# A change to a kernel

A Trainium2 kernel in Tile for eight cores. Each change is traced through the code before it is run; then its result is given, and at the end why.

## The inputs

From the reference program:

~~~python
kernel_name = 'mk_decoder_postln_d1_seqx_r4_5496be'
~~~

The reference program's inputs, by name, type and shape, before any split over the cores:

~~~text
x: bfloat16 [8, 112, 512]
ctx_1024: bfloat16 [8, 375, 256]
L0_attn_wq: bfloat16 [512, 512]
L0_attn_wk: bfloat16 [512, 512]
L0_attn_wv: bfloat16 [512, 512]
L0_attn_wo: bfloat16 [512, 512]
L0_xattn_Wq: bfloat16 [512, 2048]
L0_xattn_Wk: bfloat16 [256, 2048]
L0_xattn_Wv: bfloat16 [256, 2048]
L0_xattn_Wo: bfloat16 [2048, 512]
L0_xattn_gq: bfloat16 [128]
L0_xattn_gk: bfloat16 [128]
L0_ffn_gate_w: bfloat16 [8, 512]
L0_ffn_gate_bias: bfloat16 [8]
L0_ffn_shared_gw: bfloat16 [1408, 512]
L0_ffn_shared_dw: bfloat16 [512, 704]
L0_ffn_up_w: bfloat16 [8, 704, 512]
L0_ffn_down_w: bfloat16 [8, 512, 352]
~~~

## The kernel

This version passes the check below.

~~~python
from contextlib import ExitStack
import concourse.bass as bass
import concourse.tile as tile
from concourse import mybir
from concourse.replica_groups import get_cc_xor_peer_info, get_hbm_peer
F32 = mybir.dt.float32
BF = mybir.dt.bfloat16
U32 = mybir.dt.uint32
ALU = mybir.AluOpType
ACTF = mybir.ActivationFunctionType
AX = mybir.AxisListType
ENG = mybir.EngineType
T = 112
D = 512
H = 16
HD = 32
XD = 128
KV = 375
CD = 256
E_ = 8
EH = 4
HID = 352
HS = 704
KT = [(0, 128), (128, 128), (256, 119)]
NEG = -1.0e30
MESH = ("core_a", "core_b", "hbm")
def input_shard_spec():
    return {
        "x": (MESH, None, None),
        "ctx_1024": (MESH, None, None),
        "L0_ffn_up_w": ("hbm", None, None),
        "L0_ffn_down_w": ("hbm", None, None),
    }
def kernel(tc, ins, outs):
    nc = tc.nc
    ins = {k: v[tuple(slice(None) for _ in v.shape)] for k, v in ins.items()}
    outs = [o[tuple(slice(None) for _ in o.shape)] for o in outs]
    x_d = ins["x"][0]
    ctx_d = ins["ctx_1024"][0]
    out_d = outs[0]
    with (
        tc.sbuf_pool(name="const", bufs=1) as cp,
        tc.sbuf_pool(name="wts", bufs=1) as wp,
        tc.sbuf_pool(name="act", bufs=1) as ap,
        tc.sbuf_pool(name="work", bufs=2) as kp,
        tc.psum_pool(name="ps", bufs=1) as pp,
        tc.manual_schedule(engines={ENG.PE, ENG.Activation, ENG.DVE, ENG.SP}),
        ExitStack() as stack,
    ):
        def bank(tag, bufs):
            def alloc(shape, dt=F32):
                return pp.tile(shape, dt, tag=tag, bufs=bufs, name="ps_" + tag)
            return alloc
        sc, mm, ac, py = bank("sc", 3), bank("mm", 2), bank("ac", 2), bank("py", 1)
        mmul = nc.tensor.matmul
        dve, act = nc.vector, nc.scalar
        act.preload_act_table_set("natural_log_exp_and_others")
        load = nc.sync.dma_start
        x_sb = ap.tile([T, D], BF, name="x_sb")
        load(out=x_sb[:], in_=x_d)
        ctx_sb = ap.tile([128, 3, CD], BF, name="ctx_sb")
        load(out=ctx_sb[:, 0:2, :], in_=ctx_d[0:256, :].rearrange("(t p) c -> p t c", p=128))
        load(out=ctx_sb[0:119, 2, :], in_=ctx_d[256:375, :])
        w_attn = wp.tile([128, 4, 4, D], BF, name="w_attn", tag="w_attn")
        wT = {n: w_attn[:, i] for i, n in enumerate(("wq", "wk", "wv", "wo"))}
        for n in ("wq", "wk", "wv"):
            load(out=wT[n], in_=ins["L0_attn_" + n], transpose=True)
        Wk = wp.tile([128, 2, 2048], BF, name="Wk")
        load(out=Wk[:], in_=ins["L0_xattn_Wk"].rearrange("(c p) n -> p c n", p=128))
        load(out=wT["wo"], in_=ins["L0_attn_wo"], transpose=True)
        Wq = []
        for i in range(2):
            w = wp.tile([128, 4, 1024], BF, name=f"Wq{i}")
            load(out=w[:], in_=ins["L0_xattn_Wq"][:, 1024 * i:1024 * i + 1024].rearrange("(c p) n -> p c n", p=128))
            Wq.append(w)
        Wv = wp.tile([128, 2, 2048], BF, name="Wv")
        load(out=Wv[:], in_=ins["L0_xattn_Wv"].rearrange("(c p) n -> p c n", p=128))
        Wo = wp.tile([128, 16, D], BF, name="Wo")
        load(out=Wo[:], in_=ins["L0_xattn_Wo"].rearrange("(c p) n -> p c n", p=128))
        gwT = wp.tile([128, 4, 2 * HS], BF, name="gwT")
        load(out=gwT[:], in_=ins["L0_ffn_shared_gw"], transpose=True)
        dwT = wp.tile([128, 6, D], BF, name="dwT")
        dw = ins["L0_ffn_shared_dw"]
        load(out=dwT[:, 0:5, :], in_=dw[:, 0:640], transpose=True)
        load(out=dwT[:, 5:6, :], in_=dw[:, 576:704], transpose=True)
        upT = []
        dnT = wp.tile([128, 3, EH * D], BF, name="dnT")
        dsrc = ins["L0_ffn_down_w"].rearrange("e c h -> (e c) h")
        for i in range(2):
            u = wp.tile([128, 4, 2 * HS], BF, name=f"upT{i}", tag="w_attn" if i else "upT0")
            load(out=u[:], in_=ins["L0_ffn_up_w"][2 * i:2 * i + 2].rearrange("e h c -> (e h) c"), transpose=True)
            upT += [u[:, :, 0:HS], u[:, :, HS:2 * HS]]
            if i == 0:
                load(out=dnT[:, 0:2, :], in_=dsrc[:, 0:256], transpose=True)
                load(out=dnT[:, 2:3, :], in_=dsrc[:, 224:352], transpose=True)
        warm = cp.tile([128, 512], BF, name="warm")
        dve.memset(warm[:], 0.0)
        ident = cp.tile([128, 128], BF, name="ident")
        dve.memset(ident[:], 0.0)
        nc.gpsimd.affine_select(
            out=ident[:], in_=ident[:], compare_op=ALU.not_equal, fill=1.0, base=0,
            pattern=[[-1, 128]], channel_multiplier=1,
        )
        mq = cp.tile([T, 4, T], BF, name="mq")
        dve.memset(mq[:], 0.0)
        nc.gpsimd.affine_select(
            out=mq[:], in_=mq[:], compare_op=ALU.is_ge, fill=NEG, base=32,
            pattern=[[0, 4], [-1, T]], channel_multiplier=1,
        )
        mk = cp.tile([T, 4, T], BF, name="mk")
        dve.memset(mk[:], 0.0)
        nc.gpsimd.affine_select(
            out=mk[:], in_=mk[:], compare_op=ALU.is_ge, fill=NEG, base=32,
            pattern=[[0, 4], [1, T]], channel_multiplier=-1,
        )
        eps = cp.tile([128, 2], F32, name="eps")
        dve.memset(eps[:, 0:1], 1e-5)
        dve.memset(eps[:, 1:2], 128e-5)
        ones = cp.tile([128, 128], BF, name="ones")
        dve.memset(ones[:], 1.0)
        nm1 = ap.tile([T, 128], BF, name="nm1")
        dve.memset(nm1[:], 0.0)
        rk = ap.tile([128, 2, 3, 2, 128], BF, name="rk")
        dve.memset(rk[:], 0.0)
        v1 = ap.tile([T, H, HD + 1], BF, name="v1")
        nc.gpsimd.memset(v1[:, :, HD:HD + 1], 1.0)
        gq = cp.tile([128, 1], BF, name="gq")
        gk = cp.tile([128, 1], BF, name="gk")
        nc.gpsimd.dma_start(out=gq[:], in_=ins["L0_xattn_gq"].unsqueeze(1))
        nc.gpsimd.dma_start(out=gk[:], in_=ins["L0_xattn_gk"].unsqueeze(1))
        gate_sb = cp.tile([E_, D], BF, name="gate_sb")
        nc.gpsimd.dma_start(out=gate_sb[:], in_=ins["L0_ffn_gate_w"])
        gbias = cp.tile([T, E_], BF, name="gbias")
        nc.gpsimd.dma_start(out=gbias[:], in_=ins["L0_ffn_gate_bias"].partition_broadcast(T))
        iota8 = cp.tile([T, E_], F32, name="iota8")
        nc.gpsimd.iota(iota8[:], pattern=[[1, E_]], base=0, channel_multiplier=0,
                       allow_small_or_imprecise_dtypes=True)
        g2 = cp.tile([128, 1], F32, name="g2")
        nc.gpsimd.tensor_tensor(out=g2[:], in0=gq[:], in1=gk[:], op=ALU.mult)
        libw = cp.tile([128, 8], BF, name="libw")
        nc.gpsimd.partition_broadcast(libw[:], warm[0:1, 0:8])
        my_e = (dve.partition_id() & 1) * EH
        def keep_warm(p, n):
            for _ in range(n):
                mmul(p[:], warm[:, 0:128], warm[:], start=True, stop=True, skip_group_check=True)
        keep_warm(mm([128, 512]), 8)
        def transposes(p, src, rows, chunks):
            for c in chunks:
                nc.tensor.transpose(p[:, c, :], src[0:rows, c * 128:(c + 1) * 128], ident[0:rows, 0:rows])
        ctxT = ap.tile([128, 2, 384], BF, name="ctxT")
        k2 = ap.tile([128, H, 384], BF, name="k2", tag="k2")
        pss = {}
        def ctx_T(t):
            k0, n = KT[t]
            p = mm([128, 2, 128], BF)
            for c in range(2):
                nc.tensor.transpose(p[:, c, 0:n], ctx_sb[0:n, t, c * 128:(c + 1) * 128], ident[0:n, 0:n])
            dve.tensor_copy(out=ctxT[:, :, k0:k0 + n], in_=p[:, :, 0:n])
        sqs = {}
        def K(*hs):
            for h in hs:
                p = mm([128, KV])
                for c in range(2):
                    mmul(p[:], Wk[:, c, h * 128:(h + 1) * 128], ctxT[:, c, 0:KV], start=(c == 0), stop=(c == 1))
                act.copy(out=k2[:, h, 0:KV], in_=p[:])
        def ksq(*hs):
            for h in hs:
                sqs[h] = kp.tile([128, KV], BF, name="sq", bufs=4)
                dve.tensor_tensor(out=sqs[h][:], in0=k2[:, h, 0:KV], in1=k2[:, h, 0:KV], op=ALU.mult)
        def kss(*hs):
            for h in hs:
                hf, j = divmod(h, 8)
                if j == 0:
                    pss[hf] = sc([128, 3, 8])
                sq = sqs.pop(h)
                for t, (k0, n) in enumerate(KT):
                    mmul(pss[hf][0:n, t, j:j + 1], sq[:, k0:k0 + n], ones[:, 0:1], start=True, stop=True, skip_group_check=True)
        def krsq(hf):
            lr = kp.tile([128, 3, 8], F32, name="lr")
            for t0, t1, n in ((0, 2, 128), (2, 3, 119)):
                act.activation(out=lr[0:n, t0:t1], in_=pss[hf][0:n, t0:t1], func=ACTF.Ln, scale=1.0 / XD, bias=eps[0:n, 0:1])
                act.activation(
                    out=rk[0:n, hf, t0:t1].rearrange("p t s (i z) -> p t s i z", i=4)[:, :, :, :, 0:1],
                    in_=lr[0:n, t0:t1].rearrange("p t (i s z) -> p t s i z", s=2, z=1), func=ACTF.Exp, scale=-0.5)
        rb = {}
        def krT(hf):
            prk = mm([128, 2, 384], BF)
            for s in range(2):
                for t, (k0, n) in enumerate(KT):
                    nc.tensor.transpose(prk[:, s, k0:k0 + n], rk[0:n, hf, t, s, :], ident[0:n, 0:n])
            rkT = kp.tile([128, 2, 384], BF, name="rkT")
            dve.tensor_copy(out=rkT[:, :, 0:KV], in_=prk[:, :, 0:KV])
            for i in range(4):
                r = rb[4 * hf + i] = ap.tile([128, 2, KV], BF, name=f"rb{hf}{i}")
                nc.gpsimd.partition_broadcast(r[:], rkT[32 * i:32 * i + 1, :, 0:KV])
        def ln_stats(r):
            st = kp.tile([T, 6], F32, name="st")
            mv = kp.tile([T, 2], F32, name="mv")
            dve.bn_stats(out=st[:], in_=r[:])
            dve.bn_aggr(out=mv[:], in_=st[:])
            return mv
        def ln_rstd(mv):
            rstd = kp.tile([T, 1], F32, name="rstd")
            act.activation(out=rstd[:], in_=mv[:, 1:2], func=ACTF.Ln, bias=eps[0:T, 0:1])
            act.activation(out=rstd[:], in_=rstd[:], func=ACTF.Exp, scale=-0.5)
            return rstd
        def ln_out(o, r, mv, rstd):
            dve.tensor_scalar(out=o, in0=r[:], scalar1=mv[:, 0:1], scalar2=rstd[:], op0=ALU.subtract, op1=ALU.mult)
        xT = ap.tile([128, 4, T], BF, name="xT")
        p = ac([128, 4, T], BF)
        transposes(p, x_sb, T, range(4))
        dve.tensor_copy(out=xT[:], in_=p[:])
        ctx_T(0)
        ctx_T(1)
        qT = ap.tile([128, 4, T], BF, name="qT")
        kT = ap.tile([128, 4, T], BF, name="kT")
        pq = sc([128, 4, T])
        for m in range(4):
            for c in range(4):
                mmul(pq[:, m, :], wT["wq"][:, c, m * 128:(m + 1) * 128], xT[:, c, :], start=(c == 0), stop=(c == 3))
        dve.tensor_scalar(out=qT[:], in0=pq[:], scalar1=HD ** -0.5, scalar2=None, op0=ALU.mult)
        ctx_T(2)
        keep_warm(mm([128, 512]), 3)
        pk = sc([128, 4, T])
        for m in range(4):
            for c in range(4):
                mmul(pk[:, m, :], wT["wk"][:, c, m * 128:(m + 1) * 128], xT[:, c, :], start=(c == 0), stop=(c == 3))
        act.copy(out=kT[:], in_=pk[:])
        S = [sc([T, 4, T]), sc([T, 4, T]), sc([T, 4, T]), py([T, 4, T])]
        for c in range(4):
            for i in range(4):
                r = slice(32 * i, 32 * i + 32)
                mmul(S[i][:, c, :], qT[r, c, :], kT[r, c, :], start=(c == 0), stop=False, skip_group_check=True)
        for i in range(4):
            mmul(S[i][:, :, 33:T], ident[0:T, 0:T], mq[:, :, 33:T], start=False, stop=True, skip_group_check=True)
            dve.tensor_reduce(out=nm1[:, 4 * i:4 * i + 4], in_=S[i][:], axis=AX.X, op=ALU.max, negate=True)
        pv = ac([T, D])
        for c in range(4):
            mmul(pv[:], xT[:, c, :], wT["wv"][:, c, :], start=(c == 0), stop=(c == 3))
        act.copy(out=v1[:, :, 0:HD], in_=pv[:].rearrange("p (h d) -> p h d", h=H))
        P1 = ap.tile([T, 4, 4, T], BF, name="P1")
        ST = [sc([T, 4, T]), sc([T, 4, T]), sc([T, 4, T]), py([T, 4, T])]
        for i in range(4):
            r = slice(32 * i, 32 * i + 32)
            for c in range(4):
                mmul(ST[i][:, c, :], kT[r, c, :], qT[r, c, :], start=(c == 0), stop=False, skip_group_check=True)
        pnm = ac([128, T], BF)
        nc.tensor.transpose(pnm[:], nm1[:], ident[0:T, 0:T])
        nmT = kp.tile([128, T], BF, name="nmT")
        dve.tensor_copy(out=nmT[:], in_=pnm[:])
        for i in range(4):
            mmul(ST[i][:, :, 0:79], ident[0:T, 0:T], mk[:, :, 0:79], start=False, stop=False, skip_group_check=True)
        for i in range(4):
            for c in range(4):
                mmul(ST[i][:, c, :], ident[:, 4 * i + c:4 * i + c + 1].to_broadcast([128, T]), nmT[:],
                     start=False, stop=True, skip_group_check=True)
            act.activation(out=P1[:, i], in_=ST[i][:], func=ACTF.Exp)
        K(0, 1)
        o1 = ap.tile([T, D], BF, name="o1")
        o1v = o1[:].rearrange("p (h d) -> p h d", h=H)
        o1T = ap.tile([128, 4, T], BF, name="o1T")
        po = [ac([T, 8, HD + 1]), ac([T, 8, HD + 1])]
        for i in range(4):
            for c in range(4):
                h = 4 * c + i
                mmul(po[c // 2][:, h % 8, :], P1[:, i, c, :], v1[:, h, :], start=(i == 0 and c % 2 == 0), stop=(i == 3), skip_group_check=True)
        for half in range(2):
            rs = kp.tile([T, 8, 1], F32, name="rs")
            dve.reciprocal(out=rs[:], in_=po[half][:, :, HD:HD + 1])
            dve.tensor_tensor(out=o1v[:, 8 * half:8 * half + 8, :], in0=po[half][:, :, 0:HD],
                              in1=rs[:].to_broadcast([T, 8, HD]), op=ALU.mult)
        K(2, 3)
        py1 = py([T, D])
        mmul(py1[:], ident[0:T, 0:T], x_sb[:], start=True, stop=False)
        p = ac([128, 4, T], BF)
        transposes(p, o1, T, range(4))
        dve.tensor_copy(out=o1T[:], in_=p[:])
        ksq(0, 1, 2, 3)
        K(4)
        for c in range(4):
            mmul(py1[:], o1T[:, c, :], wT["wo"][:, c, :], start=False, stop=(c == 3))
        mv1 = ln_stats(py1)
        K(5)
        kss(0, 1, 2, 3)
        rstd1 = ln_rstd(mv1)
        ksq(4)
        x1b = ap.tile([T, D], BF, name="x1b")
        ln_out(x1b[:], py1, mv1, rstd1)
        K(6, 7)
        kss(4)
        p = ac([128, 4, T], BF)
        transposes(p, x1b, T, range(4))
        x1T = ap.tile([128, 4, T], BF, name="x1T")
        dve.tensor_copy(out=x1T[:], in_=p[:])
        q2, sqq, pqs, rq, Pn, PT, PC, o2T = {}, {}, {}, {}, {}, {}, {}, {}
        def Qa(g):
            p = pqs[g] = sc([128, 4, T])
            for j in range(4):
                h = (4 * g + j) % 8
                for c in range(4):
                    mmul(p[:, j, :], Wq[g // 2][:, c, h * 128:(h + 1) * 128], x1T[:, c, :], start=(c == 0), stop=(c == 3))
            sqq[g] = kp.tile([128, 4, T], BF, name="sqq")
            act.activation(out=sqq[g][:], in_=p[:], func=ACTF.Square)
            q2[g] = kp.tile([128, 4, T], BF, name="q2", bufs=3)
            dve.tensor_scalar(out=q2[g][:], in0=p[:], scalar1=g2[:], scalar2=None, op0=ALU.mult)
        def Qb(g):
            ps = mm([T, 4])
            for j in range(4):
                mmul(ps[:, j:j + 1], sqq[g][:, j, :], ones[:, 0:1], start=True, stop=True, skip_group_check=True)
            rq[g] = kp.tile([T, 4], F32, name="rq", bufs=3)
            act.activation(out=rq[g][:], in_=ps[:], func=ACTF.Ln, bias=eps[0:T, 1:2])
            act.activation(out=rq[g][:], in_=rq[g][:], func=ACTF.Exp, scale=-0.5)
        smax, ssum = {}, {}
        def Sx(g, jj):
            if jj == 0:
                smax[g] = kp.tile([T, 4], F32, name="smax")
                ssum[g] = kp.tile([T, 4], F32, name="ssum")
                Pn[g] = kp.tile([T, 4, KV], BF, name="Pn")
            js = (2 * jj, 2 * jj + 1)
            sn = {}
            for j in js:
                s = sc([T, KV])
                mmul(s[:], q2[g][:, j, :], k2[:, 4 * g + j, 0:KV], start=True, stop=True)
                sn[j] = kp.tile([T, KV], F32, name="sn", bufs=4)
                dve.tensor_tensor_reduce(out=sn[j][:], in0=s[:], in1=rb[2 * g + jj][0:T, j % 2, :], scale=rq[g][:, j:j + 1],
                                         scalar=-3.0e38, op0=ALU.mult, op1=ALU.max, accum_out=smax[g][:, j:j + 1])
            sl = slice(2 * jj, 2 * jj + 2)
            dve.tensor_scalar(out=smax[g][:, sl], in0=smax[g][:, sl], scalar1=-1.0, scalar2=None, op0=ALU.mult)
            for j in js:
                act.activation(out=Pn[g][:, j, :], in_=sn[j][:], func=ACTF.Exp, bias=smax[g][:, j:j + 1],
                               accum_out=ssum[g][:, j:j + 1])
        def Sn(g, jj):
            sl = slice(2 * jj, 2 * jj + 2)
            dve.reciprocal(out=ssum[g][:, sl], in_=ssum[g][:, sl])
            for j in (2 * jj, 2 * jj + 1):
                dve.tensor_scalar(out=Pn[g][:, j, :], in0=Pn[g][:, j, :], scalar1=ssum[g][:, j:j + 1], scalar2=None, op0=ALU.mult)
        def PTx(g, t):
            k0, n = KT[t]
            if t == 0:
                PT[g] = kp.tile([128, 3, 4, T], BF, name="PT")
            p = mm([128, 4, T], BF)
            for j in range(4):
                nc.tensor.transpose(p[0:n, j, :], Pn[g][:, j, k0:k0 + n], ident[0:T, 0:T])
            (act.copy if t == 1 else dve.tensor_copy)(out=PT[g][0:n, t], in_=p[0:n])
        def PCx(g):
            PC[g] = kp.tile([128, 2, 4, T], BF, name="PC")
            for cc in range(2):
                p = ac([128, 4, T])
                for t, (k0, n) in enumerate(KT):
                    mmul(p[:], ctx_sb[0:n, t, cc * 128:(cc + 1) * 128], PT[g][0:n, t], start=(t == 0), stop=(t == 2))
                (dve.tensor_copy if cc else act.copy)(out=PC[g][:, cc], in_=p[:])
        def Ox(g):
            p = sc([128, 4, T])
            for j in range(4):
                h = 4 * g + j
                for cc in range(2):
                    mmul(p[:, j, :], Wv[:, cc, h * 128:(h + 1) * 128], PC[g][:, cc, j, :], start=(cc == 0), stop=(cc == 1))
            o2T[g] = kp.tile([128, 4, T], BF, name="o2T")
            act.copy(out=o2T[g][:], in_=p[:])
        def Wox(g):
            for j in range(4):
                mmul(py2[:], o2T[g][:, j, :], Wo[:, 4 * g + j, :], start=False, stop=(g == 3 and j == 3))
        Qa(0)
        ksq(5, 6, 7)
        kss(5, 6, 7)
        krsq(0)
        Qb(0)
        krT(0)
        x1 = ap.tile([T, D], F32, name="x1")
        ln_out(x1[:], py1, mv1, rstd1)
        x1lo = ap.tile([T, D], BF, name="x1lo")
        dve.tensor_tensor(out=x1lo[:], in0=x1[:], in1=x1b[:], op=ALU.subtract)
        Qa(1)
        Qb(1)
        K(8, 9)
        ksq(8, 9)
        py2 = py([T, D])
        mmul(py2[:], ident[0:T, 0:T], x1b[:], start=True, stop=False)
        mmul(py2[:], ident[0:T, 0:T], x1lo[:], start=False, stop=False)
        K(10, 11)
        Sx(0, 0)
        ksq(10, 11)
        kss(8, 9)
        K(12, 13)
        Sx(0, 1)
        Sn(0, 0)
        ksq(12, 13)
        kss(10, 11)
        K(14, 15)
        Sn(0, 1)
        ksq(14, 15)
        kss(12, 13)
        for g in range(4):
            PTx(g, 0)
            PTx(g, 1)
            if g == 0:
                kss(14, 15)
                krsq(1)
            if g < 3:
                Sx(g + 1, 0)
            PTx(g, 2)
            if g == 0:
                krT(1)
            if g:
                Ox(g - 1)
            if g < 3:
                Sx(g + 1, 1)
                Sn(g + 1, 0)
            PCx(g)
            if g:
                Wox(g - 1)
            if g < 2:
                Qa(g + 2)
                Qb(g + 2)
            if g < 3:
                Sn(g + 1, 1)
        gateT = cp.tile([128, 4, E_], BF, name="gateT")
        pg = mm([128, 4, E_], BF)
        for c in range(4):
            nc.tensor.transpose(pg[:, c, :], gate_sb[:, c * 128:(c + 1) * 128], ident[0:E_, 0:E_])
        dve.tensor_copy(out=gateT[:], in_=pg[:])
        Ox(3)
        Wox(3)
        mv2 = ln_stats(py2)
        keep_warm(mm([128, 512]), 8)
        rstd2 = ln_rstd(mv2)
        x2b = ap.tile([T, D], BF, name="x2b")
        ln_out(x2b[:], py2, mv2, rstd2)
        act.preload_act_table_set("silu_and_others")
        p = ac([128, 4, T], BF)
        transposes(p, x2b, T, range(4))
        x2T = ap.tile([128, 4, T], BF, name="x2T")
        dve.tensor_copy(out=x2T[:], in_=p[:])
        x2 = ap.tile([T, D], F32, name="x2")
        ln_out(x2[:], py2, mv2, rstd2)
        x2Tn = ap.tile([128, 4, T], BF, name="x2Tn")
        got = ap.tile([T, D], F32, name="got")
        every = ap.tile([T, 7, D], BF, name="every", tag="k2")
        nc.gpsimd.memset(every[:], 0.0)
        exchange = tc.collective(replica_groups=[list(range(8))], shared_outs=[x2Tn[:], got[:], every[:]], sems=3)
        cc = stack.enter_context(exchange)
        def swap(dst, src, recv):
            for arm in tc.SwitchCoreId([ENG.Pool]):
                to = get_hbm_peer(arm.pa)
                cc.remote_dma(dst, src, remote_sem=recv, pid=to.peer_pid,
                              routing_id=to.peer_routing_id, dma_engine_mask=to.peer_dma_mask)
            cc.wait_inc(recv, to.peer_dma_mask.bit_count(), acquire=[dst])
        swap(x2Tn[:], x2T[:], cc.sems[0])
        def router(xt, name):
            plg = ac([T, E_])
            for c in range(4):
                mmul(plg[:], xt[:, c, :], gateT[:, c, :], start=(c == 0), stop=(c == 3))
            sig = kp.tile([T, E_], F32, name="sig")
            act.activation(out=sig[:], in_=plg[:], func=ACTF.Tanh, scale=0.5)
            dve.tensor_scalar(out=sig[:], in0=sig[:], scalar1=0.5, scalar2=0.5, op0=ALU.mult, op1=ALU.add)
            bia = kp.tile([T, E_], F32, name="bia")
            dve.tensor_tensor(out=bia[:], in0=sig[:], in1=gbias[:], op=ALU.add)
            m8 = kp.tile([T, 8], F32, name="m8")
            i8 = kp.tile([T, 8], U32, name="i8")
            f8 = kp.tile([T, 8], F32, name="f8")
            dve.max(out=m8[:], in_=bia[:])
            dve.max_index(out=i8[:], in_max=m8[:], in_values=bia[:])
            dve.tensor_copy(out=f8[:], in_=i8[:])
            we = kp.tile([T, E_], F32, name="we")
            w0 = kp.tile([T, E_], F32, name="w0")
            dve.scalar_tensor_tensor(out=w0[:], in0=iota8[:], scalar=f8[:, 0:1], in1=sig[:], op0=ALU.is_equal, op1=ALU.mult)
            dve.scalar_tensor_tensor(out=we[:], in0=iota8[:], scalar=f8[:, 1:2], in1=sig[:], op0=ALU.is_equal, op1=ALU.mult)
            den = kp.tile([T, 1], F32, name="den")
            dve.tensor_tensor(out=we[:], in0=we[:], in1=w0[:], op=ALU.add)
            dve.tensor_reduce(out=den[:], in_=we[:], axis=AX.X, op=ALU.add)
            dve.reciprocal(out=den[:], in_=den[:])
            mine = ap.tile([T, EH], F32, name=name)
            dve.tensor_scalar(out=mine[:], in0=we[:, bass.ds(my_e, EH)], scalar1=den[:], scalar2=None, op0=ALU.mult)
            return mine
        def glu(w, xt, cg, cu):
            pgt = sc([128, 3, T])
            put = mm([128, 3, T])
            for pt, cs in ((pgt, cg), (put, cu)):
                for k in range(3):
                    for c in range(4):
                        mmul(pt[:, k, :], w[:, c, cs[k]:cs[k] + 128], xt[:, c, :], start=(c == 0), stop=(c == 3))
            sg = kp.tile([128, 3, T], BF, name="sg")
            act.activation(out=sg[:], in_=pgt[:], func=ACTF.Silu)
            h = kp.tile([128, 3, T], BF, name="hT", bufs=3)
            dve.tensor_tensor(out=h[:], in0=put[:], in1=sg[:], op=ALU.mult)
            return h
        hc = [0, 128, 256, 384, 512, 576]
        hk = [128, 128, 128, 128, 64, 128]
        ec = [0, 128, 224]
        ek = [128, 96, 128]
        def glu_s(half):
            return glu(gwT, x2T, [HS + c for c in hc[3 * half:3 * half + 3]], hc[3 * half:3 * half + 3])
        def down_s(pd, half, h):
            for k in range(3):
                i = 3 * half + k
                mmul(pd[:], h[0:hk[i], k, :], dwT[0:hk[i], i, :], start=(i == 0), stop=(i == 5))
        def glu_e(e, xt):
            return glu(upT[e], xt, ec, [HID + c for c in ec])
        def down_e(e, h):
            pd = ac([T, D])
            for k in range(3):
                mmul(pd[:], h[0:ek[k], k, :], dnT[0:ek[k], k, e * D:(e + 1) * D], start=(k == 0), stop=(k == 2))
            return pd
        acc = ap.tile([T, D], F32, name="acc")
        accn = ap.tile([T, D], F32, name="accn")
        h0 = glu_s(0)
        h1 = glu_s(1)
        we = router(x2T, "we")
        pd = py([T, D])
        down_s(pd, 0, h0)
        wen = router(x2Tn, "wen")
        h = glu_e(0, x2Tn)
        down_s(pd, 1, h1)
        dve.tensor_tensor(out=acc[:], in0=pd[:], in1=x2[:], op=ALU.add)
        for n in range(2 * EH):
            e = n % EH
            if n < 2 * EH - 1:
                hn = glu_e((n + 1) % EH, x2Tn if n + 1 < EH else x2T)
            if n == 2 * EH - 2:
                dve.tensor_tensor(out=acc[:], in0=acc[:], in1=got[:], op=ALU.add)
            pd = down_e(e, h)
            h = hn
            if n == 0:
                dve.tensor_scalar(out=accn[:], in0=pd[:], scalar1=wen[:, 0:1], scalar2=None, op0=ALU.mult)
            elif n < EH:
                dve.scalar_tensor_tensor(out=accn[:], in0=pd[:], scalar=wen[:, e:e + 1], in1=accn[:], op0=ALU.mult, op1=ALU.add)
            else:
                dve.scalar_tensor_tensor(out=acc[:], in0=pd[:], scalar=we[:, e:e + 1], in1=acc[:], op0=ALU.mult, op1=ALU.add)
            if n == EH - 1:
                swap(got[:], accn[:], cc.sems[1])
        act.preload_act_table_set("natural_log_exp_and_others")
        y = ap.tile([T, D], BF, name="y")
        mv3 = ln_stats(acc)
        ln_out(y[:], acc, mv3, ln_rstd(mv3))
        load(out=out_d[0], in_=y[:])
        recv = cc.sems[2]
        for arm in tc.SwitchCoreId([ENG.Pool]):
            rank = arm.logical % 8
            if rank:
                to = get_cc_xor_peer_info(arm.logical, rank, node_id_4=arm.node_id_4)
                cc.remote_dma(every[:, rank - 1], y[:], remote_sem=recv, pid=to.peer_pid,
                              routing_id=to.peer_routing_id, dma_engine_mask=to.peer_dma_mask)
            else:
                inc = 0
                for r in range(1, 8):
                    back = get_cc_xor_peer_info(arm.logical + r, r, node_id_4=arm.node_id_4)
                    inc += back.peer_dma_mask.bit_count()
                cc.wait_inc(recv, inc, acquire=[every[:]])
        load(out=out_d[1:8].rearrange("r p f -> p r f"), in_=every[:])
~~~

## The check

Each version is built for the chip and then run in the instruction-level simulator with its race detector on. The run must end, and the outputs must be finite and agree with the reference within bounds. A version can fail by a data race, a semaphore race, a deadlock, NaN or inf, wrong values, a read of memory that it has not written, or a refusal by the build. The simulator fills memory that was never written with NaN and refuses most reads of bytes that still belong to an earlier tile. Tile gives a tile its slot at its first write; tiles of one tag take their slots in the order in which the code first writes them, while other ready work may be reordered; a deadlock over slots is found when the kernel is built.

## Change 1, to the kernel above

~~~diff
--- before.py
+++ after.py
@@ -275,10 +275,11 @@
         p = ac([128, 4, T], BF)
         transposes(p, o1, T, range(4))
         dve.tensor_copy(out=o1T[:], in_=p[:])
-        ksq(0, 1, 2, 3)
+        ksq(0, 1)
         K(4)
         for c in range(4):
             mmul(py1[:], o1T[:, c, :], wT["wo"][:, c, :], start=False, stop=(c == 3))
+        ksq(2, 3)
         mv1 = ln_stats(py1)
         K(5)
         kss(0, 1, 2, 3)
@@ -287,11 +288,16 @@
         x1b = ap.tile([T, D], BF, name="x1b")
         ln_out(x1b[:], py1, mv1, rstd1)
         K(6, 7)
-        kss(4)
+        ksq(5)
         p = ac([128, 4, T], BF)
         transposes(p, x1b, T, range(4))
+        kss(4, 5)
+        ksq(6)
         x1T = ap.tile([128, 4, T], BF, name="x1T")
         dve.tensor_copy(out=x1T[:], in_=p[:])
+        ksq(7)
+        kss(6, 7)
+        krsq(0)
         q2, sqq, pqs, rq, Pn, PT, PC, o2T = {}, {}, {}, {}, {}, {}, {}, {}
         def Qa(g):
             p = pqs[g] = sc([128, 4, T])
@@ -301,21 +307,21 @@
                     mmul(p[:, j, :], Wq[g // 2][:, c, h * 128:(h + 1) * 128], x1T[:, c, :], start=(c == 0), stop=(c == 3))
             sqq[g] = kp.tile([128, 4, T], BF, name="sqq")
             act.activation(out=sqq[g][:], in_=p[:], func=ACTF.Square)
-            q2[g] = kp.tile([128, 4, T], BF, name="q2", bufs=3)
+            q2[g] = kp.tile([128, 4, T], BF, name="q2", bufs=4)
             dve.tensor_scalar(out=q2[g][:], in0=p[:], scalar1=g2[:], scalar2=None, op0=ALU.mult)
         def Qb(g):
             ps = mm([T, 4])
             for j in range(4):
                 mmul(ps[:, j:j + 1], sqq[g][:, j, :], ones[:, 0:1], start=True, stop=True, skip_group_check=True)
-            rq[g] = kp.tile([T, 4], F32, name="rq", bufs=3)
+            rq[g] = kp.tile([T, 4], F32, name="rq", bufs=4)
             act.activation(out=rq[g][:], in_=ps[:], func=ACTF.Ln, bias=eps[0:T, 1:2])
             act.activation(out=rq[g][:], in_=rq[g][:], func=ACTF.Exp, scale=-0.5)
         smax, ssum = {}, {}
         def Sx(g, jj):
             if jj == 0:
-                smax[g] = kp.tile([T, 4], F32, name="smax")
-                ssum[g] = kp.tile([T, 4], F32, name="ssum")
-                Pn[g] = kp.tile([T, 4, KV], BF, name="Pn")
+                smax[g] = kp.tile([T, 4], F32, name="smax", bufs=3)
+                ssum[g] = kp.tile([T, 4], F32, name="ssum", bufs=3)
+                Pn[g] = kp.tile([T, 4, KV], BF, name="Pn", bufs=3)
             js = (2 * jj, 2 * jj + 1)
             sn = {}
             for j in js:
@@ -341,14 +347,14 @@
             p = mm([128, 4, T], BF)
             for j in range(4):
                 nc.tensor.transpose(p[0:n, j, :], Pn[g][:, j, k0:k0 + n], ident[0:T, 0:T])
-            (act.copy if t == 1 else dve.tensor_copy)(out=PT[g][0:n, t], in_=p[0:n])
+            (dve.tensor_copy if t == 2 else act.copy)(out=PT[g][0:n, t], in_=p[0:n])
         def PCx(g):
             PC[g] = kp.tile([128, 2, 4, T], BF, name="PC")
             for cc in range(2):
                 p = ac([128, 4, T])
                 for t, (k0, n) in enumerate(KT):
                     mmul(p[:], ctx_sb[0:n, t, cc * 128:(cc + 1) * 128], PT[g][0:n, t], start=(t == 0), stop=(t == 2))
-                (dve.tensor_copy if cc else act.copy)(out=PC[g][:, cc], in_=p[:])
+                act.copy(out=PC[g][:, cc], in_=p[:])
         def Ox(g):
             p = sc([128, 4, T])
             for j in range(4):
@@ -361,59 +367,63 @@
             for j in range(4):
                 mmul(py2[:], o2T[g][:, j, :], Wo[:, 4 * g + j, :], start=False, stop=(g == 3 and j == 3))
         Qa(0)
-        ksq(5, 6, 7)
-        kss(5, 6, 7)
-        krsq(0)
+        K(8)
+        krT(0)
         Qb(0)
-        krT(0)
-        x1 = ap.tile([T, D], F32, name="x1")
-        ln_out(x1[:], py1, mv1, rstd1)
-        x1lo = ap.tile([T, D], BF, name="x1lo")
-        dve.tensor_tensor(out=x1lo[:], in0=x1[:], in1=x1b[:], op=ALU.subtract)
+        K(9)
         Qa(1)
+        ksq(8, 9)
+        K(10)
         Qb(1)
-        K(8, 9)
-        ksq(8, 9)
+        kss(8, 9)
+        K(11)
+        Sx(0, 0)
+        ksq(10, 11)
+        Qa(2)
+        K(12)
+        kss(10, 11)
+        Sx(0, 1)
+        Qb(2)
+        K(13)
+        ksq(12, 13)
+        Sn(0, 0)
+        Qa(3)
+        kss(12, 13)
+        Sx(1, 0)
+        Sn(0, 1)
+        K(14, 15)
+        Qb(3)
+        ksq(14, 15)
+        Sx(1, 1)
+        kss(14, 15)
+        krsq(1)
         py2 = py([T, D])
         mmul(py2[:], ident[0:T, 0:T], x1b[:], start=True, stop=False)
-        mmul(py2[:], ident[0:T, 0:T], x1lo[:], start=False, stop=False)
-        K(10, 11)
-        Sx(0, 0)
-        ksq(10, 11)
-        kss(8, 9)
-        K(12, 13)
-        Sx(0, 1)
-        Sn(0, 0)
-        ksq(12, 13)
-        kss(10, 11)
-        K(14, 15)
-        Sn(0, 1)
-        ksq(14, 15)
-        kss(12, 13)
         for g in range(4):
-            PTx(g, 0)
-            PTx(g, 1)
-            if g == 0:
-                kss(14, 15)
-                krsq(1)
-            if g < 3:
-                Sx(g + 1, 0)
-            PTx(g, 2)
+            for t in range(3):
+                PTx(g, t)
             if g == 0:
                 krT(1)
+                Sn(1, 0)
+                Sn(1, 1)
+            if g < 2:
+                Sx(g + 2, 0)
             if g:
                 Ox(g - 1)
-            if g < 3:
-                Sx(g + 1, 1)
-                Sn(g + 1, 0)
+            if g < 2:
+                Sx(g + 2, 1)
             PCx(g)
             if g:
                 Wox(g - 1)
             if g < 2:
-                Qa(g + 2)
-                Qb(g + 2)
-            if g < 3:
-                Sn(g + 1, 1)
+                Sn(g + 2, 0)
+                Sn(g + 2, 1)
+            if g == 2:
+                x1 = ap.tile([T, D], F32, name="x1")
+                ln_out(x1[:], py1, mv1, rstd1)
+                x1lo = ap.tile([T, D], BF, name="x1lo")
+                dve.tensor_tensor(out=x1lo[:], in0=x1[:], in1=x1b[:], op=ALU.subtract)
+                mmul(py2[:], ident[0:T, 0:T], x1lo[:], start=False, stop=False)
         gateT = cp.tile([128, 4, E_], BF, name="gateT")
         pg = mm([128, 4, E_], BF)
         for c in range(4):
~~~

### Trace

1. The diff, hunk by hunk.
- `ksq(0, 1, 2, 3)` splits into `ksq(0, 1)` and `ksq(2, 3)`; tag `sq`, 4 slots.
- `ksq(5)`, `kss(4, 5)`, `ksq(6)`, `ksq(7)`, `kss(6, 7)`, `krsq(0)` move before `Qa`; tags `sq` and `lr`, bank tag `sc` (`pss[0]`).
- `q2` and `rq` go to 4 buffers; `smax`, `ssum` and `Pn` go to 3.
- `PTx` and `PCx` change the engine of some evacuations to `act.copy`.
- The driver is reordered: `K(8..15)`, `Qa(2)`, `Qa(3)`, `Sx(1, *)` and `krsq(1)` come before the loop; `py2 = py([T, D])` comes just before it.
- `x1`, `ln_out(x1[:], py1, ...)`, `x1lo` and its matmul into `py2` move into the loop at `g == 2`.

2. `sq`: is a fifth square needed before a slot is free? Squares 0 to 3 fill the four slots. `kss(0, 1, 2, 3)` precedes `ksq(4)`, so PE releases them first. Then 4 and 5 are read by `kss(4, 5)`, 6 and 7 by `kss(6, 7)`. At most four are live. Every `ksq(h)` follows its `K(h)`: 2 and 3 after `K(2, 3)`, 5 after `K(5)`, 6 and 7 after `K(6, 7)`. Closed.

3. `pss[0]`: columns j=0..7 come from `kss(0,1,2,3)`, `kss(4, 5)`, `kss(6, 7)`, all before `krsq(0)`. For `pss[1]`, `kss(8, 9)`, `kss(10, 11)`, `kss(12, 13)` and `kss(14, 15)` precede `krsq(1)`. No column is read unwritten. Each `pss` holds one of the three `sc` slots while `Qa` and `Sx` turn over the other two; each `Sx` score tile is freed by its `tensor_tensor_reduce`, each `Qa` tile by Square and `tensor_scalar`.

4. Are `rb` and `rq` written before `Sx`? `Sx(0, 0)` reads `rb[0]` and `rq[0]`: `krT(0)` and `Qb(0)` precede it. `Sx(1, 1)` reads `rb[3]`, also from `krT(0)`, and `rq[1]` from `Qb(1)`. `Sx(2, 0)`, in trip g=0, reads `rb[4]`; `krT(1)` stands a few lines above it. `Sx(3, 1)` in trip g=1 reads `rb[7]`. All are written.

5. `sqq` has two slots: `Qa(2)` follows `Qb(1)`, and `Qa(3)` follows `Qb(2)`; at most two are live. `Pn` has three: `Sx(2, 0)` in trip 0 takes the third, and `Pn[3]` in trip 1 takes the slot of `Pn[0]`, whose last reader is `PTx(0, 2)`, earlier. `Sn(0, *)` precede `PTx(0, 0)`; `Sn(1, *)` run in trip 0, `Sn(2, *)` in trip 0 and `Sn(3, *)` in trip 1, each before its `PTx`. Closed.

6. Engines: ScalarE may read PSUM and write SBUF, so the new `act.copy` evacuations are legal.

7. Space, per partition, padded to 32 bytes.
- Weights: `w_attn` 16384, `Wk` 8192, `Wq` 16384, `Wv` 8192, `Wo` 16384, `gwT` 11264, `dwT` 6144, `upT0` 11264, `dnT` 12288 = 106496.
- `const` is 4640. `act` is 58080, with `k2` 12288 (shared by `every`) and `rb` 8 × 1504.
- `work`: `sq` 3072, `rkT` 3072, `q2` 3584, `Pn` 9024, `sn` 6016, `PT` 5376, `PC` 3584, `sqq` and `o2T` 3584, `hT` and `sg` 3360, the small tiles 1728 = 42400.

The total is 211616. The Trainium skill's SBUF page leaves about 208 KiB usable, so it fits by about 1,200. Narrow, but no refusal is shown.

8. `py1` and `py2`: can both be alive? `py` is `bank("py", 1)`, a single slot. PSUM has eight banks: 3 + 2 + 2 + 1 uses all of them, so there is no spare. The PE order now contains `py2 = py([T, D])` and `mmul(py2[:], ident[0:T, 0:T], x1b[:], start=True, stop=False)` before `for g in range(4)`. That matmul is the first write of `py2`, so it takes the slot and must wait until every accessor of `py1` has finished.

9. Who are the accessors of `py1`? The `wo` matmuls, `ln_stats(py1)`, `ln_out(x1b[:], py1, mv1, rstd1)`, and now `ln_out(x1[:], py1, mv1, rstd1)` under `if g == 2:`. Before the diff, that last read stood ahead of `py2`. Now it is in the third trip, on DVE.

10. Can DVE reach that read while PE is held at the `py2` matmul? `tc.manual_schedule(engines={ENG.PE, ENG.Activation, ENG.DVE, ENG.SP})` names both PE and DVE, so both follow the order of the code.
- Trip g=0: `PTx(0, 2)` issues `dve.tensor_copy` from a bank that four PE transposes fill; these stand after the `py2` matmul on PE. DVE stops there at the latest.
- Trip g=1: the DVE copy of `PTx(1, 2)` needs PE again.
- Trip g=2: only after `PTx(2, 2)` and `Wox(1)` does the code reach `ln_out(x1[:], py1, ...)`.

So PE waits for the release of `py1`, the release waits for the DVE read at g=2, and that read stands behind a DVE copy that waits for PE. The cycle closes.

11. Could the read be hoisted? Its data (`py1`, `mv1`, `rstd1`) are ready early and `x1` has its own slot, so an unordered DVE could run it first. The manual schedule over DVE removes that freedom.

12. Would stale or overwritten data be met instead? No: the slot is not handed over before release, so `py2` never overwrites `py1`. The accumulation itself would be sound: `x1lo` enters `py2` with `start=False` at g=2, before the `stop` in `Wox(3)`. `mv1` and `rstd1` survive until then, since `ln_stats` next runs after the loop.

13. Weighing. The tag counts, the score scales and the engine operands hold; the space sum is tight but fits. The one fault is the late `py1` read behind `py2` in a one-slot tag, present on every schedule that keeps PE and DVE in code order. The forecast is a deadlock over the `py` slot, expected to be found when the kernel is built.

Verdict before the run: it deadlocks (chance of passing: 6 in 100).

### Result

The version deadlocked.

~~~text
concourse.bass_interp.DeadlockException: Deadlock detected!
Tile every_1051 (needed by I-1052, InstMemset from kernel.py::449) is waiting for a slot of tag 'k2' of pool 'act' (bufs=1); all of that tag's slots are held by k2_198.
Tile ps_py_742 (needed by I-743, InstMatmult from kernel.py::401) is waiting for a slot of tag 'py' of pool 'ps' (bufs=1); all of that tag's slots are held by ps_py_385.
If the tiles on a line above must be live at the same time, raise bufs= for their tag or give some of them another tag.
Core 0, ins I-746, InstMatmult from kernel.py::349 deadlocked waiting for instruction I-743, InstMatmult from kernel.py::401 to start in instruction I-746
Core 0, ins I-747, InstMatmult from kernel.py::349 deadlocked waiting for instruction I-746, InstMatmult from kernel.py::349 to start in instruction I-747
Core 0, ins I-748, InstMatmult from kernel.py::349 deadlocked waiting for instruction I-746, InstMatmult from kernel.py::349 to start in instruction I-748
Core 0, ins I-750, InstTensorCopy from kernel.py::350 deadlocked waiting for instruction I-749, InstMatmult from kernel.py::349 to complete in instruction I-750
Core 0, ins I-750, InstTensorCopy from kernel.py::350 deadlocked waiting for instruction I-746, InstMatmult from kernel.py::349 to complete in instruction I-750
Core 0, ins I-750, InstTensorCopy from kernel.py::350 deadlocked waiting for instruction I-748, InstMatmult from concourse/ker
~~~

## Trying a fix

Steps 8 to 10 found it: `ps_py_742`, needed by I-743 at line 401, waits for `ps_py_385`, which is `py1`; transpose I-746 and copy I-750 queue behind. The repair puts only the last `py1` read before `py2`; all eight banks are taken, so `bufs=2` cannot serve.

~~~diff
--- before.py
+++ after.py
@@ -398,4 +398,6 @@
         kss(14, 15)
         krsq(1)
+        x1 = ap.tile([T, D], F32, name="x1")
+        ln_out(x1[:], py1, mv1, rstd1)
         py2 = py([T, D])
         mmul(py2[:], ident[0:T, 0:T], x1b[:], start=True, stop=False)
@@ -420,6 +422,4 @@
                 Sn(g + 2, 1)
             if g == 2:
-                x1 = ap.tile([T, D], F32, name="x1")
-                ln_out(x1[:], py1, mv1, rstd1)
                 x1lo = ap.tile([T, D], BF, name="x1lo")
                 dve.tensor_tensor(out=x1lo[:], in0=x1[:], in1=x1b[:], op=ALU.subtract)
~~~

Every `py1` accessor now precedes the first write of `py2` on the ordered engines, so the slot can pass on. `x1` and `x1b` have slots of their own, so the late `x1lo` subtract and matmul can stay at `g == 2`, before the stop in `Wox(3)`. No tile grows. The remaining risk is a hidden fault elsewhere in the reordered loop or the narrow SBUF margin; recounted live tiles of `sc`, `mm`, `sq` and `Pn` stay within their slots. Chance of passing: 88 in 100.

The patched version passed the check.

The run confirms that releasing `py1` before `py2` cures the fault, here and for the check; the patched version was not run on a chip. It bears out the forecast on the loop and the SBUF margin. Only the late place of `ln_out(x1[:], py1, mv1, rstd1)` is given up; `x1lo` and its matmul stay at `g == 2`. The read could also stand earlier, for example right after `ln_out(x1b[:], py1, mv1, rstd1)`.

## Why change 1 failed

The slot rule in the check and `bank("py", 1)` decide the case: `py2` can be first written only after every accessor of the tile before it is done, and `manual_schedule` keeps PE and DVE in code order. Before the change, `ln_out(x1[:], py1, mv1, rstd1)` stood ahead of `py2 = py([T, D])`, so that read needed nothing that PE had queued behind the slot wait. The message's line on `every_1051` and `k2_198` follows from this: the last reads of `k2`, the score matmuls of `Sx(2, *)` and `Sx(3, *)`, stand on PE behind that wait, and the patch leaves tag `k2` alone.

On a chip. The build stops while the instructions are being ordered, so no program exists and nothing reaches a chip.

The trace in hindsight. The forecast was right, by the true cause; steps 8 to 10 decided it. One sentence of step 3 is false for `pss[0]`: the diff puts `krsq(0)` before `Qa(0)`, so in code order no `Qa` or `Sx` stands between the first write and the last read of `pss[0]`, and only `pss[1]` has them there. This only eases the pressure on `sc`. The sums recount: 106496 + 4640 + 58080 + 42400 = 211616 bytes, about 1,200 under the usable space of about 212,800; the banks are 3 + 2 + 2 + 1 = 8.

Steps 10 and 11 rest on reading `manual_schedule` as code order per engine. The visible message supports that for PE; the link to the late read on DVE is not in the visible text, and the pass after that read alone was moved agrees with it. The patched version keeps the new `q2`, `rq`, `smax`, `ssum` and `Pn` buffer counts and every tile size, so the slots in step 5 and the fit in step 7 hold under the check. Step 9's list of accessors omits the identity matmul of `x_sb` into `py1`, which changes nothing.

To carry over. When a read of a tile is moved later in a manually scheduled kernel, check that it still comes before the first write of the tile that needs its slot (in a one-slot tag, the next tile); if not, check whether the reading engine must first wait for work queued behind that write.
